# Filler matmuls on TensorE through the start-up phases (transposes, the continued-fraction scan, the first normalised transpose) of the decoder kernel

A Trainium2 kernel in raw Bass, reviewed for correctness before it was run.

## The reference

~~~python
import numpy as np
import jax
import jax.numpy as jnp
def _softmax(x, axis=-1):
    return jax.nn.softmax(x, axis=axis)
def _gelu(x):
    return jax.nn.gelu(x, approximate=True)
def _silu(x):
    return jax.nn.silu(x)
def _sigmoid(x):
    return jax.nn.sigmoid(x)
def _layernorm(x, axis=-1, eps=1e-05):
    m = jnp.mean(x, axis=axis, keepdims=True)
    v = jnp.var(x, axis=axis, keepdims=True)
    return (x - m) / jnp.sqrt(v + eps)
def _scatter_add(tgt, idx, src, axis=0):
    return tgt.at[idx].add(src)
def _segment_sum(src, seg, n):
    return jax.ops.segment_sum(src, seg, n)
kernel_name = 'mk_decoder_postln_d1_seqx_r8_62f7e4'
def setup_inputs(seed: int=0):
    np.random.seed(seed)
    _w = jnp.asarray
    def _rec_inputs():
        import jax
        import jax.numpy as jnp
        _rk = jax.random.key(seed)
        x = -0.0005847 + 1 * jax.random.normal(jax.random.fold_in(_rk, 1), (32, 128, 128), jnp.float32)
        _lenS = 128 - jax.random.randint(jax.random.fold_in(_rk, 7), (32,), 0, max(1, 128 // 4) + 1, jnp.int32)
        _lenS2 = 128 - jax.random.randint(jax.random.fold_in(_rk, 8), (32,), 0, max(1, 128 // 4) + 1, jnp.int32)
        _ctx_1024P = jax.random.normal(jax.random.fold_in(_rk, 11), (32, 16, 128), jnp.float32)
        _ctx_1024c = jax.random.dirichlet(jax.random.fold_in(_rk, 511), 0.3 * jnp.ones((16,), jnp.float32), (32, 128))
        _ctx_1024t = jnp.einsum('bsk,bkd->bsd', _ctx_1024c, _ctx_1024P)
        _ctx_1024t = _ctx_1024t * jax.lax.rsqrt(jnp.mean(jnp.square(_ctx_1024t)) + 1e-12) * 0.953939
        ctx_1024 = 2.81802e-05 + 1.00001 * (_ctx_1024t + 0.3 * jax.random.normal(jax.random.fold_in(_rk, 611), (32, 128, 128), jnp.float32))
        _validS = jnp.arange(128)[None, :] < _lenS[:, None]
        _validS2 = jnp.arange(128)[None, :] < _lenS2[:, None]
        _causal = jnp.tril(jnp.ones((128, 128), dtype=bool))
        mask_BxS2_ik1 = jnp.where(jnp.broadcast_to(_validS2[:, :], (32, 128)), 1, 0).astype(jnp.int32)
        return (x, ctx_1024, mask_BxS2_ik1)
    x, ctx_1024, mask_BxS2_ik1 = _rec_inputs()
    def _L0_attn_setup():
        import jax, jax.numpy as jnp
        import numpy as np
        B, N, D = (4, 256, 128)
        H, HD = (8, 64)
        FF = 512
        ETA = 0.1
        DT = 0.01
        GAMMA_FLOOR = 0.1
        EPS = 1e-05
        def layernorm(x, g, b):
            m = jnp.mean(x, -1, keepdims=True)
            v = jnp.var(x, -1, keepdims=True)
            return (x - m) * jax.lax.rsqrt(v + EPS) * g + b
        def _cf_scan(d):
            dT = jnp.swapaxes(d, 0, 1)
            def step(c, di):
                a = di - 1.0 / c
                return (a, a)
            _, rest = jax.lax.scan(step, dT[0], dT[1:])
            return jnp.swapaxes(jnp.concatenate([dT[:1], rest], 0), 0, 1)
        def bk_core_diag(V, gamma):
            d = jax.lax.complex(V + 2.0, -gamma)
            a = _cf_scan(d)
            b = _cf_scan(d[:, ::-1])[:, ::-1]
            G = 1.0 / (a + b - d)
            return jnp.stack([G.real, G.imag], axis=-1)
        def hebbian_scan(q, k, v, gamma):
            qT = jnp.transpose(q, (1, 0, 2, 3))
            kT = jnp.transpose(k, (1, 0, 2, 3))
            vT = jnp.transpose(v, (1, 0, 2, 3))
            gT = jnp.swapaxes(gamma, 0, 1)
            W0 = jnp.zeros((q.shape[0], H, HD, HD), dtype=q.dtype)
            def step(W, inp):
                q_t, k_t, v_t, g_t = inp
                decay = jnp.exp(-g_t * DT)[:, None, None, None]
                W = decay * W + ETA * (k_t[..., :, None] * v_t[..., None, :])
                o = jnp.einsum('bhd,bhde->bhe', q_t, W)
                return (W, o)
            _, outs = jax.lax.scan(step, W0, (qT, kT, vT, gT))
            return jnp.transpose(outs, (1, 0, 2, 3)).reshape(q.shape[0], q.shape[1], H * HD)
        key = jax.random.key(seed)
        ks = jax.random.split(key, 12)
        s = lambda fan: 1.0 / np.sqrt(fan)
        return {'x': jax.random.normal(ks[0], (B, N, D), jnp.float32), 'ln1_g': jnp.ones((D,), jnp.float32), 'ln1_b': jnp.zeros((D,), jnp.float32), 'ln2_g': jnp.ones((D,), jnp.float32), 'ln2_b': jnp.zeros((D,), jnp.float32), 'ln3_g': jnp.ones((D,), jnp.float32), 'ln3_b': jnp.zeros((D,), jnp.float32), 'w_pot': jax.random.normal(ks[1], (D, 2), jnp.float32) * s(D), 'b_pot': jnp.zeros((2,), jnp.float32), 'w_bk': jax.random.normal(ks[2], (2, D), jnp.float32) * s(2), 'b_bk': jnp.zeros((D,), jnp.float32), 'w_qkv': jax.random.normal(ks[3], (D, 3 * H * HD), jnp.float32) * s(D), 'b_qkv': jnp.zeros((3 * H * HD,), jnp.float32), 'w_out': jax.random.normal(ks[4], (H * HD, D), jnp.float32) * s(H * HD), 'b_out': jnp.zeros((D,), jnp.float32), 'w_ff1': jax.random.normal(ks[5], (D, FF), jnp.float32) * s(D), 'b_ff1': jnp.zeros((FF,), jnp.float32), 'w_ff2': jax.random.normal(ks[6], (FF, D), jnp.float32) * s(FF), 'b_ff2': jnp.zeros((D,), jnp.float32)}
    _L0_attn_all = _L0_attn_setup()
    _L0_attn_in = {k: v for k, v in _L0_attn_all.items() if k in ('ln1_g', 'ln1_b', 'ln2_g', 'ln2_b', 'ln3_g', 'ln3_b', 'w_pot', 'b_pot', 'w_bk', 'b_bk', 'w_qkv', 'b_qkv', 'w_out', 'b_out', 'w_ff1', 'b_ff1', 'w_ff2', 'b_ff2')}
    del _L0_attn_all
    def _L0_xattn_setup():
        import jax, jax.numpy as jnp
        import numpy as np
        DIM = 128
        NUM_HEADS = 16
        HEAD_DIM = DIM // NUM_HEADS
        SCALE = HEAD_DIM ** (-0.5)
        def _split_heads(x):
            B, L, _ = x.shape
            return x.reshape(B, L, NUM_HEADS, HEAD_DIM).transpose(0, 2, 1, 3)
        key = jax.random.key(seed)
        ks = jax.random.split(key, 12)
        B, Q, S = (4, 900, 512)
        inp = {'query_vectors': jax.random.normal(ks[0], (B, Q, DIM), jnp.float32), 'key_input_flatten': jax.random.normal(ks[1], (B, S, DIM), jnp.float32), 'value_input_flatten': jax.random.normal(ks[2], (B, S, DIM), jnp.float32), 'attention_mask': jax.random.randint(ks[3], (B, S), 0, 2, jnp.int32), 'Wq': jax.random.normal(ks[4], (DIM, DIM), jnp.float32) * 0.02, 'bq': jnp.zeros((DIM,), jnp.float32), 'Wk': jax.random.normal(ks[5], (DIM, DIM), jnp.float32) * 0.02, 'bk': jnp.zeros((DIM,), jnp.float32), 'Wv': jax.random.normal(ks[6], (DIM, DIM), jnp.float32) * 0.02, 'bv': jnp.zeros((DIM,), jnp.float32), 'Wo': jax.random.normal(ks[7], (DIM, DIM), jnp.float32) * 0.02, 'bo': jnp.zeros((DIM,), jnp.float32)}
        return inp
    _L0_xattn_all = _L0_xattn_setup()
    _L0_xattn_in = {k: v for k, v in _L0_xattn_all.items() if k in ('Wq', 'bq', 'Wk', 'bk', 'Wv', 'bv', 'Wo', 'bo')}
    del _L0_xattn_all
    def _L0_ffn_setup():
        import jax, jax.numpy as jnp
        import numpy as np
        B, S, H, M, E, K = (4, 256, 128, 512, 8, 2)
        key = jax.random.key(seed)
        ks = jax.random.split(key, 6)
        x = jax.random.normal(ks[0], (B, S, H), dtype=jnp.float32)
        Wr = jax.random.normal(ks[1], (E, H), dtype=jnp.float32) * (1.0 / np.sqrt(H))
        W1 = jax.random.normal(ks[2], (E, M, H), dtype=jnp.float32) * np.sqrt(2.0 / (H + M))
        b1 = jax.random.normal(ks[3], (E, M), dtype=jnp.float32) * 1e-06
        W2 = jax.random.normal(ks[4], (E, H, M), dtype=jnp.float32) * np.sqrt(2.0 / (H + M))
        b2 = jax.random.normal(ks[5], (E, H), dtype=jnp.float32) * 1e-06
        return {'x': x, 'Wr': Wr, 'W1': W1, 'b1': b1, 'W2': W2, 'b2': b2}
    _L0_ffn_all = _L0_ffn_setup()
    _L0_ffn_in = {k: v for k, v in _L0_ffn_all.items() if k in ('Wr', 'W1', 'b1', 'W2', 'b2')}
    del _L0_ffn_all
    return {'x': x, 'ctx_1024': ctx_1024, 'mask_BxS2_ik1': mask_BxS2_ik1, 'L0_attn_ln1_g': _L0_attn_in['ln1_g'], 'L0_attn_ln1_b': _L0_attn_in['ln1_b'], 'L0_attn_ln2_g': _L0_attn_in['ln2_g'], 'L0_attn_ln2_b': _L0_attn_in['ln2_b'], 'L0_attn_ln3_g': _L0_attn_in['ln3_g'], 'L0_attn_ln3_b': _L0_attn_in['ln3_b'], 'L0_attn_w_pot': _L0_attn_in['w_pot'], 'L0_attn_b_pot': _L0_attn_in['b_pot'], 'L0_attn_w_bk': _L0_attn_in['w_bk'], 'L0_attn_b_bk': _L0_attn_in['b_bk'], 'L0_attn_w_qkv': _L0_attn_in['w_qkv'], 'L0_attn_b_qkv': _L0_attn_in['b_qkv'], 'L0_attn_w_out': _L0_attn_in['w_out'], 'L0_attn_b_out': _L0_attn_in['b_out'], 'L0_attn_w_ff1': _L0_attn_in['w_ff1'], 'L0_attn_b_ff1': _L0_attn_in['b_ff1'], 'L0_attn_w_ff2': _L0_attn_in['w_ff2'], 'L0_attn_b_ff2': _L0_attn_in['b_ff2'], 'L0_xattn_Wq': _L0_xattn_in['Wq'], 'L0_xattn_bq': _L0_xattn_in['bq'], 'L0_xattn_Wk': _L0_xattn_in['Wk'], 'L0_xattn_bk': _L0_xattn_in['bk'], 'L0_xattn_Wv': _L0_xattn_in['Wv'], 'L0_xattn_bv': _L0_xattn_in['bv'], 'L0_xattn_Wo': _L0_xattn_in['Wo'], 'L0_xattn_bo': _L0_xattn_in['bo'], 'L0_ffn_Wr': _L0_ffn_in['Wr'], 'L0_ffn_W1': _L0_ffn_in['W1'], 'L0_ffn_b1': _L0_ffn_in['b1'], 'L0_ffn_W2': _L0_ffn_in['W2'], 'L0_ffn_b2': _L0_ffn_in['b2']}
def reference(x, ctx_1024, mask_BxS2_ik1, L0_attn_ln1_g, L0_attn_ln1_b, L0_attn_ln2_g, L0_attn_ln2_b, L0_attn_ln3_g, L0_attn_ln3_b, L0_attn_w_pot, L0_attn_b_pot, L0_attn_w_bk, L0_attn_b_bk, L0_attn_w_qkv, L0_attn_b_qkv, L0_attn_w_out, L0_attn_b_out, L0_attn_w_ff1, L0_attn_b_ff1, L0_attn_w_ff2, L0_attn_b_ff2, L0_xattn_Wq, L0_xattn_bq, L0_xattn_Wk, L0_xattn_bk, L0_xattn_Wv, L0_xattn_bv, L0_xattn_Wo, L0_xattn_bo, L0_ffn_Wr, L0_ffn_W1, L0_ffn_b1, L0_ffn_W2, L0_ffn_b2):
    import jax
    import jax.numpy as jnp
    def _L0_attn_ref(x, ln1_g, ln1_b, ln2_g, ln2_b, ln3_g, ln3_b, w_pot, b_pot, w_bk, b_bk, w_qkv, b_qkv, w_out, b_out, w_ff1, b_ff1, w_ff2, b_ff2):
        import jax, jax.numpy as jnp
        import numpy as np
        B, N, D = (4, 256, 128)
        H, HD = (8, 64)
        FF = 512
        ETA = 0.1
        DT = 0.01
        GAMMA_FLOOR = 0.1
        EPS = 1e-05
        def layernorm(x, g, b):
            m = jnp.mean(x, -1, keepdims=True)
            v = jnp.var(x, -1, keepdims=True)
            return (x - m) * jax.lax.rsqrt(v + EPS) * g + b
        def _cf_scan(d):
            dT = jnp.swapaxes(d, 0, 1)
            def step(c, di):
                a = di - 1.0 / c
                return (a, a)
            _, rest = jax.lax.scan(step, dT[0], dT[1:])
            return jnp.swapaxes(jnp.concatenate([dT[:1], rest], 0), 0, 1)
        def bk_core_diag(V, gamma):
            d = jax.lax.complex(V + 2.0, -gamma)
            a = _cf_scan(d)
            b = _cf_scan(d[:, ::-1])[:, ::-1]
            G = 1.0 / (a + b - d)
            return jnp.stack([G.real, G.imag], axis=-1)
        def hebbian_scan(q, k, v, gamma):
            qT = jnp.transpose(q, (1, 0, 2, 3))
            kT = jnp.transpose(k, (1, 0, 2, 3))
            vT = jnp.transpose(v, (1, 0, 2, 3))
            gT = jnp.swapaxes(gamma, 0, 1)
            W0 = jnp.zeros((q.shape[0], H, HD, HD), dtype=q.dtype)
            def step(W, inp):
                q_t, k_t, v_t, g_t = inp
                decay = jnp.exp(-g_t * DT)[:, None, None, None]
                W = decay * W + ETA * (k_t[..., :, None] * v_t[..., None, :])
                o = jnp.einsum('bhd,bhde->bhe', q_t, W)
                return (W, o)
            _, outs = jax.lax.scan(step, W0, (qT, kT, vT, gT))
            return jnp.transpose(outs, (1, 0, 2, 3)).reshape(q.shape[0], q.shape[1], H * HD)
        b, n, d = x.shape
        xn1 = layernorm(x, ln1_g, ln1_b)
        pot = xn1 @ w_pot + b_pot
        V = pot[..., 0]
        gamma = jax.nn.softplus(pot[..., 1]) + GAMMA_FLOOR
        bk_features = bk_core_diag(V, gamma)
        x = x + bk_features @ w_bk + b_bk
        xn2 = layernorm(x, ln2_g, ln2_b)
        qkv = (xn2 @ w_qkv + b_qkv).reshape(b, n, 3, H, HD)
        q, k, v = (qkv[:, :, 0], qkv[:, :, 1], qkv[:, :, 2])
        heb = hebbian_scan(q, k, v, gamma)
        x = x + heb @ w_out + b_out
        xn3 = layernorm(x, ln3_g, ln3_b)
        x = x + jax.nn.gelu(xn3 @ w_ff1 + b_ff1) @ w_ff2 + b_ff2
        return x
    def _L0_xattn_ref(query_vectors, key_input_flatten, value_input_flatten, attention_mask, Wq, bq, Wk, bk, Wv, bv, Wo, bo):
        import jax, jax.numpy as jnp
        import numpy as np
        DIM = 128
        NUM_HEADS = 16
        HEAD_DIM = DIM // NUM_HEADS
        SCALE = HEAD_DIM ** (-0.5)
        def _split_heads(x):
            B, L, _ = x.shape
            return x.reshape(B, L, NUM_HEADS, HEAD_DIM).transpose(0, 2, 1, 3)
        B, Q, D = query_vectors.shape
        q = _split_heads(query_vectors @ Wq.T + bq) * SCALE
        k = _split_heads(key_input_flatten @ Wk.T + bk)
        v = _split_heads(value_input_flatten @ Wv.T + bv)
        scores = jnp.einsum('bhqd,bhsd->bhqs', q, k)
        scores = scores + attention_mask.astype(scores.dtype)[:, None, None, :] * -100.0
        probs = jax.nn.softmax(scores, axis=-1)
        ctx = jnp.einsum('bhqs,bhsd->bhqd', probs, v)
        ctx = ctx.transpose(0, 2, 1, 3).reshape(B, Q, D)
        return ctx @ Wo.T + bo
    def _L0_ffn_ref(x, Wr, W1, b1, W2, b2):
        import jax, jax.numpy as jnp
        import numpy as np
        B, S, H, M, E, K = (4, 256, 128, 512, 8, 2)
        logits = jnp.einsum('bsh,eh->bse', x, Wr)
        probs = jax.nn.softmax(logits, axis=-1)
        top_v, top_i = jax.lax.top_k(probs, K)
        top_v = top_v / jnp.sum(top_v, axis=-1, keepdims=True)
        out = jnp.zeros_like(x)
        for e in range(E):
            w_e = jnp.sum(jnp.where(top_i == e, top_v, 0.0), axis=-1)
            h = jnp.einsum('bsh,mh->bsm', x, W1[e]) + b1[e]
            h = jax.nn.gelu(h, approximate=False)
            y = jnp.einsum('bsm,hm->bsh', h, W2[e]) + b2[e]
            out = out + y * w_e[..., None]
        return out
    x = _layernorm(x + _L0_attn_ref(x, L0_attn_ln1_g, L0_attn_ln1_b, L0_attn_ln2_g, L0_attn_ln2_b, L0_attn_ln3_g, L0_attn_ln3_b, L0_attn_w_pot, L0_attn_b_pot, L0_attn_w_bk, L0_attn_b_bk, L0_attn_w_qkv, L0_attn_b_qkv, L0_attn_w_out, L0_attn_b_out, L0_attn_w_ff1, L0_attn_b_ff1, L0_attn_w_ff2, L0_attn_b_ff2), axis=-1)
    x = _layernorm(x + _L0_xattn_ref(x, ctx_1024, ctx_1024, mask_BxS2_ik1, L0_xattn_Wq, L0_xattn_bq, L0_xattn_Wk, L0_xattn_bk, L0_xattn_Wv, L0_xattn_bv, L0_xattn_Wo, L0_xattn_bo), axis=-1)
    x = _layernorm(x + _L0_ffn_ref(x, L0_ffn_Wr, L0_ffn_W1, L0_ffn_b1, L0_ffn_W2, L0_ffn_b2), axis=-1)
    return x
_drawn_inputs = setup_inputs
def setup_inputs(seed=0):
    import zlib
    import numpy as np
    out = dict(_drawn_inputs(seed))
    spreads = {'L0_attn_ln1_g': (1.0, 0.2),
     'L0_attn_ln1_b': (0.0, 0.1),
     'L0_attn_ln2_g': (1.0, 0.2),
     'L0_attn_ln2_b': (0.0, 0.1),
     'L0_attn_ln3_g': (1.0, 0.2),
     'L0_attn_ln3_b': (0.0, 0.268),
     'L0_attn_b_pot': (0.0, 0.1),
     'L0_attn_b_bk': (0.0, 0.1),
     'L0_attn_b_qkv': (0.0, 0.1),
     'L0_attn_b_out': (0.0, 0.1),
     'L0_attn_b_ff1': (0.0, 0.27),
     'L0_attn_b_ff2': (0.0, 0.1),
     'L0_xattn_bq': (0.0, 0.8),
     'L0_xattn_bk': (0.0, 2.0),
     'L0_xattn_bv': (0.0, 0.1),
     'L0_xattn_bo': (0.0, 0.1)}
    factors = {'L0_xattn_Wq': 7.667, 'L0_xattn_Wk': 7.659, 'L0_ffn_b1': 64.0, 'L0_ffn_b2': 64.0}
    for name, (base, spread) in spreads.items():
        noise = np.random.default_rng([zlib.crc32(name.encode()), seed]).standard_normal(out[name].shape)
        drawn = base * np.exp(spread * noise) if base else spread * noise
        out[name] = jnp.asarray(drawn.astype(out[name].dtype))
    for name, factor in factors.items():
        out[name] = (out[name] * factor).astype(out[name].dtype)
    return out
~~~

## The kernel before

This version passed the check below.

Parts that the change does not touch are left out, as marked.

~~~python
from contextlib import ExitStack
import numpy as np
import concourse.bass as bass
from concourse import mybir
F32 = mybir.dt.float32
BF16 = mybir.dt.bfloat16
U32 = mybir.dt.uint32
F32R = mybir.dt.float32r
I32 = mybir.dt.int32
ALU = mybir.AluOpType
ACT = mybir.ActivationFunctionType
AX = mybir.AxisListType
P = 128
SEQS = 32
T = 4
G = SEQS // T
GT = T * P
HEADS, HD = 8, 64
PAIRS = HEADS // 2
XH, XD = 16, 8
XC = XH // 4
FF = 512
FC = FF // P
EXP = 8
TOPK = 2
TILES = SEQS * TOPK + EXP
UNROLL = 4
ROWS = 12
RW = P + 4
HOME, GATE, OWN = P, P + 1, P + 2
PADS = EXP + TILES - SEQS * TOPK
REGION = (SEQS + TILES - SEQS * TOPK + 1) * P
ETA, DT, GAMMA_FLOOR, EPS = 0.1, 0.01, 0.1, 1e-5
XSCALE = XD ** -0.5
MASKED = -100.0
CL = 8
CN = P // CL
FAR = 1.0e5
AHEAD = (["decay", "xh2T"] + [f"{n}{p}" for p in range(PAIRS) for n in ("q", "k")]
# ... lines 40 to 46 left out
JOBS = (
# ... lines 48 to 54 left out
NB = 8
BANK = dict(zip(JOBS, map(int, ("20174523061505462136103254236140537621075432105671430567346021753416752013456214"
                            "17245062176306451735204"))))
NTH = {name: sum(BANK[m] == BANK[name] for m in JOBS[:n]) for n, name in enumerate(JOBS)}
PER_GROUP = [sum(1 for b in BANK.values() if b == n) for n in range(NB)]
BANK_FIRST = {name: n % NB for n, name in enumerate(AHEAD)}
BANK_FIRST.update((name, BANK[name]) for name in ("kf", "cv", "xh3T"))
NTH_FIRST = {name: sum(BANK_FIRST[m] == BANK_FIRST[name] for m in AHEAD[:n]) for n, name in enumerate(AHEAD)}
def bank_of(g, name):
    return (BANK_FIRST if g is None else BANK)[name]
FIRST = [sum(BANK_FIRST[m] == n for m in AHEAD) for n in range(NB)]
def bass_decoder(nc, A):
    ctx = ExitStack()
    with ctx:
        def sb(name, shape, dt=F32):
            return ctx.enter_context(nc.sbuf_tensor(name, shape, dt))
        def sem(name):
            return ctx.enter_context(nc.semaphore(name))
        bank = [ctx.enter_context(nc.psum_tensor(f"bank{n}", [P, 512], F32)) for n in range(NB)]
# ... lines 74 to 152 left out
        Y = sb("Y", [2 * SEQS, CL + 2, 2, 2, CN])
# ... lines 154 to 156 left out
        C = sb("C", [2 * SEQS, CN, 2, 2, 4])
        Cs = sb("Cs", [2 * SEQS, CN, 16])
        cmax, crec = sb("cmax", [2 * SEQS, CN]), sb("crec", [2 * SEQS, CN])
        S = sb("S", [2 * SEQS, CN + 1, 4])
# ... lines 161 to 163 left out
        Z = sb("Z", [2 * SEQS, CL + 1, 4, CN])
# ... lines 165 to 272 left out
        sum_ready, bn_ready, mv_ready, vare_ready, rstd_ready, xn_ready = (
            [sem(f"{name}{n}") for n in range(4)]
            for name in ("sum_ready", "bn_ready", "mv_ready", "vare_ready", "rstd_ready", "xn_ready"))
        w2_loaded = sem("w2_loaded")
        x1b_ready, xf_ready, xsum_ready, xab_ready = (
# ... lines 278 to 301 left out
        own_ready, y_drained = sem("own_ready"), sem("y_drained")
        LN3, LN2, LNA, LNB = range(4)
        xs = nc.dram_tensor("expert_in", (EXP * REGION + GT * TOPK, RW), F32, kind="Internal").ap()
        ys = nc.dram_tensor("expert_out", (SEQS * P * TOPK + PADS * P, P), F32, kind="Internal").ap()
        def nth(g, name):
            b = bank_of(g, name)
            return NTH_FIRST[name] if g is None else g * PER_GROUP[b] + (FIRST[b] + NTH[name])
        def take(pe, g, name):
            b = bank_of(g, name)
            pe.wait_ge(free[b], nth(g, name) + 1)
# ... lines 312 to 333 left out
        PRE_LOADS = [
# ... lines 335 to 338 left out
        LOADS = [
# ... lines 340 to 361 left out
        EXPERT_LOADS = [
# ... lines 363 to 366 left out
        def _(sp):
            for q in range(4):
                sp.dma_start(x_all[:, 8 * q:8 * q + 8, :],
                             A["x"][:, 8 * q:8 * q + 8, :]).then_inc(x_loaded[q], 16)
            for dst, src in LOADS:
                sp.dma_start(dst, src).then_inc(weights_loaded, 16)
            def load_mask(at):
                sp.dma_start(mask_i[0:P:32, :], A["mask"][:, bass.ds(at, GT)].broadcast_to([4, GT])
# ... lines 375 to 419 left out
        def _(act):
            act.dma_start(ident[:, :], A["ident"]).then_inc(ident_loaded, 16)
            for dst, src in PRE_LOADS:
                act.dma_start(dst, src).then_inc(pre_loaded, 16)
            for n in range(G):
                act.wait_ge(xT_turned, n + 1)
# ... lines 426 to 434 left out
            act.wait_ge(weights_loaded, 16 * len(LOADS))
            for dst, src in EXPERT_LOADS:
                act.dma_start(dst, src).then_inc(experts_loaded, 16)
            act.wait_ge(bias_ready, 4)
            act.wait_ge(folded, 12)
            def drain(g, name, dst, func=ACT.Copy, bias=None, scale=1.0, src=None):
                b = filled(act, g, name)
                src_ap = b[:, :] if src is None else src(b)
                kw = {} if bias is None else {"bias": bias}
                nc.scalar.activation(dst, src_ap, func, scale=scale, **kw).then_inc(free[bank_of(g, name)], 1)
# ... lines 445 to 465 left out
            def context_values(g):
                drain(g, "cv", vpad[:, :, :, 0:XD].rearrange("p t h d -> p (t h) d"),
                      src=lambda b: b[:, :].rearrange("p (n d) -> p n d", d=XD))
            act.wait_ge(green_ready, 1)
            drain(None, "decay", decay[:, :, :].rearrange("p t n -> p (t n)"), ACT.Exp, scale=-DT)
            drain(None, "xh2T", xqT[:, :])
            for p in range(PAIRS):
                queries(None, p)
# ... lines 474 to 478 left out
            with act.Fori(0, G) as g:
# ... lines 480 to 484 left out
                for c in range(FC):
                    drain(g, f"ff1c{c}", hT[:, c, :], ACT.Gelu_apprx_tanh, bias=bg_ff1[:, c:c + 1])
                drain(g, "xh2T", xqT[:, :])
                for c in range(XC):
                    placed_keys(g, c)
# ... lines 490 to 552 left out
        def _(pool):
            nc.gpsimd.memset(ones[:, :], 1.0).then_inc(ones_ready, 1)
            nc.gpsimd.memset(mean_w[:, :], 1.0 / P).then_inc(ones_ready, 1)
            nc.gpsimd.memset(minus_half[:, :], -0.5).then_inc(pool_const, 1)
            nc.gpsimd.memset(Y[:, 0:2, :, :, :], 0.0).then_inc(pool_const, 1)
# ... lines 558 to 579 left out
            pool.wait_ge(weights_loaded, 16 * len(LOADS))
            nc.gpsimd.tensor_scalar(lnb_cols[:, 1, :], ones[:, :], ln2_b[:, 0:1], None, ALU.mult
                                    ).then_inc(cols_ready, 1)
            nc.gpsimd.tensor_scalar(lnb_cols[:, 2, :], ones[:, :], bv_col[:, 0:1], None, ALU.mult
                                    ).then_inc(cols_ready, 1)
            nc.gpsimd.tensor_scalar(w_out[:, :, :], w_out[:, :, :], ETA, None, ALU.mult).then_inc(folded, 1)
# ... lines 586 to 599 left out
            pool.wait_ge(gamma_ready, 1)
            def ln_scale(stage, k, t, n=1):
                last = ln_nth(k, t + n)
                pool.wait_ge(mv_ready[stage], last)
                pool.sem_inc(pool_held, 1)
                nc.gpsimd.tensor_scalar(vare[stage][:, t:t + n], mv[stage][:, t:t + n, 1], EPS, None, ALU.add
                                        ).then_inc(vare_ready[stage], n)
                pool.wait_ge(vare_ready[stage], last)
                nc.gpsimd.tensor_tensor(rstd[stage][:, t:t + n], vare[stage][:, t:t + n], minus_half[:, 0:n],
                                        ALU.pow).then_inc(rstd_ready[stage], n)
            def first_sum_in(k):
                nc.gpsimd.tensor_tensor(
# ... lines 612 to 621 left out
            def heb_residual(k, first=False):
                pool.wait_ge(sum_ready[LN2], ln_nth(k, T))
                if not first:
                    pool.wait_ge(sum_ready[LN3], ln_nth(k, 0))
                pool.sem_inc(pool_held, 1)
                nc.gpsimd.tensor_tensor(
# ... lines 628 to 633 left out
            def group_sum(k):
                pool.wait_ge(xf_ready, k + 1)
                pool.wait_ge(sum_ready[LN3], ln_nth(k, T))
                pool.sem_inc(pool_held, 1)
                nc.gpsimd.tensor_tensor(xsum[:, :, :], xf[:, :, :], xheb[:, :, :], ALU.add
# ... lines 639 to 651 left out
            for t in range(T):
                ln_scale(LN2, 0, t)
            pool.wait_ge(xn_ready[LN2], T)
            heb_residual(0, True)
            ff_residual(0)
# ... lines 657 to 660 left out
            group_sum(0)
            ln_scale(LN2, 1, 0, T)
            heb_residual(1)
            with pool.Fori(0, G) as g:
# ... lines 665 to 670 left out
                ln_scale(LNA, g, 3)
                ln_scale(LN2, g + 2, 0, T)
                row_out(1)
                pool.wait_ge(xn_ready[LNA], ln_nth(g, T - 1) + 1)
# ... lines 675 to 721 left out
        def _(dve):
            nc.vector.memset(gamma[:, SEQS:], 0.0).then_inc(scan_link, 1)
            nc.vector.memset(green[:, :, SEQS:], 0.0).then_inc(scan_link, 1)
            def first_stats(q):
                dve.wait_ge(x_loaded[q], 16)
# ... lines 727 to 734 left out
            dve.wait_ge(pre_loaded, 16 * len(PRE_LOADS))
            dve.wait_ge(ones_ready, 2)
            nc.vector.tensor_scalar(w_potg[:, :], w_pot[:, :], ln1_g[:, 0:1], None, ALU.mult
                                    ).then_inc(wpotg_ready, 1)
            nc.vector.tensor_scalar(lnb_cols[:, 0, :], ones[:, :], ln1_b[:, 0:1], None, ALU.mult
                                    ).then_inc(lnb_ready, 1)
            first_moments(0)
# ... lines 742 to 774 left out
            def link(ins):
                links[0] += 1
                ins.then_inc(scan_link, 1)
                dve.wait_ge(scan_link, links[0])
            def side(ins):
                links[0] += 1
                ins.then_inc(scan_link, 1)
            dve.wait_ge(drow_mm, 1)
            rows = 2 * SEQS
            link(nc.vector.tensor_copy(d_row[:, :, :].rearrange("p a n -> p (a n)"), bank[5][0:rows, 0:2 * P]))
            side(nc.vector.tensor_scalar(di_sign[:, 0, :], d_row[:, 1, :], -1.0, None, ALU.mult))
            link(nc.vector.tensor_copy(di_sign[:, 1, :], d_row[:, 1, :]))
            dre = d_row[:, 0, :].rearrange("p (c j) -> p c j", j=CL)
            dim = di_sign[:, :, :].rearrange("p a (c j) -> p a c j", j=CL)
            for j in range(CL):
                y1 = Y[:, j + 1, :, :, :]
                side(nc.vector.tensor_tensor(
                    Ya[:, :, :, :].rearrange("p a b c -> p (a b) c"), y1.rearrange("p a b c -> p (a b) c"),
                    dre[:, :, j].unsqueeze(1).broadcast_to([rows, 4, CN]), ALU.mult))
                link(nc.vector.tensor_tensor(
                    Yb[:, :, :, :], y1[:, :, ::-1, :],
                    dim[:, :, :, j].unsqueeze(1).broadcast_to([rows, 2, 2, CN]), ALU.mult))
                link(nc.vector.tensor_tensor(Yc[:, :, :, :], Ya[:, :, :, :], Y[:, j, :, :, :], ALU.subtract))
                link(nc.vector.tensor_tensor(Y[:, j + 2, :, :, :], Yc[:, :, :, :], Yb[:, :, :, :], ALU.add))
            for out_j in range(2):
                yj = Y[:, CL + out_j, :, :, :]
                for out_r, in_r, part, sign in ((0, 0, 0, 1.0), (0, 1, 1, -1.0), (1, 0, 1, 1.0), (1, 1, 0, 1.0)):
                    side(nc.vector.tensor_scalar(
                        C[:, :, out_j, out_r, in_r:in_r + 3:2].rearrange("p c a -> p a c"),
                        yj[:, :, part, :], sign, None, ALU.mult))
            dve.wait_ge(scan_link, links[0])
            Cf = C[:, :, :, :, :].rearrange("p c a b n -> p c (a b n)")
            link(nc.vector.tensor_reduce(cmax[:, :], Cf, AX.X, ALU.max, apply_absolute_value=True))
            link(nc.vector.reciprocal(crec[:, :], cmax[:, :]))
            link(nc.vector.tensor_tensor(Cs[:, :, :], Cf, crec[:, :].unsqueeze(2).broadcast_to([rows, CN, 16]),
                                         ALU.mult))
            for c in range(CN - 1):
                link(nc.vector.tensor_tensor(
                    Sp[:, :, :], Cs[:, c, :].rearrange("p (o n) -> p o n", o=4),
                    S[:, c, :].unsqueeze(1).broadcast_to([rows, 4, 4]), ALU.mult))
                link(nc.vector.tensor_reduce(S[:, c + 1, :], Sp[:, :, :], AX.X, ALU.add))
            Sc = S[:, 0:CN, :].rearrange("p c (a b) -> p a b c", a=2)
            side(nc.vector.tensor_copy(Sa[:, :, 0, :], Sc[:, :, 0, :]))
            side(nc.vector.tensor_scalar(Sa[:, :, 1, :], Sc[:, :, 1, :], -1.0, None, ALU.mult))
            side(nc.vector.tensor_copy(Sb[:, :, 0, :], Sc[:, :, 1, :]))
            link(nc.vector.tensor_copy(Sb[:, :, 1, :], Sc[:, :, 0, :]))
            Yf = Y[:, 1:CL + 2, :, :, :].rearrange("p j a b c -> p j (a b c)")
            for Sx, Zx, Px in ((Sa, Z, Pr), (Sb, Zb, Pi)):
                link(nc.vector.tensor_tensor(
                    Zx[:, :, :, :].rearrange("p j n c -> p j (n c)"), Yf,
                    Sx[:, :, :, :].rearrange("p a b c -> p (a b c)").unsqueeze(1).broadcast_to(
                        [rows, CL + 1, 4 * CN]), ALU.mult))
                link(nc.vector.tensor_reduce(Px[:, :, :].rearrange("p c j -> p j c"),
                                             Zx[:, :, :, :].rearrange("p j n c -> p j c n"), AX.X, ALU.add))
            pr1, pi1 = Pr[:, :, 1:CL + 1], Pi[:, :, 1:CL + 1]
            pr0, pi0 = Pr[:, :, 0:CL], Pi[:, :, 0:CL]
            def v3(buf):
                return buf[:, :].rearrange("p (c j) -> p c j", j=CL)
            side(nc.vector.tensor_tensor(v3(ra), pr0, pr0, ALU.mult))
            link(nc.vector.tensor_tensor(v3(rb), pi0, pi0, ALU.mult))
# ... lines 835 to 864 left out
            nc.vector.scalar_tensor_tensor(out=green[:, 1, 0:SEQS], in0=den[:, 1, :], scalar=-1.0,
                                           in1=gb[:, :], op0=ALU.mult, op1=ALU.mult).then_inc(green_ready, 1)
            def ln_stats(stage, k, t, src):
                dve.wait_ge(sum_ready[stage], ln_nth(k, t) + 1)
                nc.vector.bn_stats(stats[stage][:, t, :], src).then_inc(bn_ready[stage], 1)
            def ln_moments(stage, k, t):
                dve.wait_ge(bn_ready[stage], ln_nth(k, t) + 1)
                dve.sem_inc(dve_held, 1)
                nc.vector.bn_aggr(mv[stage][:, t, :], stats[stage][:, t, :]).then_inc(mv_ready[stage], 1)
            def ln_apply(stage, k, t, src, dst):
                dve.wait_ge(rstd_ready[stage], ln_nth(k, t) + 1)
                nc.vector.tensor_scalar(dst, src, mv[stage][:, t, 0:1], rstd[stage][:, t:t + 1], ALU.subtract,
                                        ALU.mult).then_inc(xn_ready[stage], 1)
            def first_sums(k):
                dve.wait_ge(xbk_ready, k + 1)
                for t in range(T):
                    nc.vector.scalar_tensor_tensor(
                        out=x1[:, t, :], in0=w_bk_bc[:, 0, :], scalar=green[:, 0, bass.ds(k * T + t, 1)],
                        in1=xbk[:, t, :], op0=ALU.mult, op1=ALU.add).then_inc(x1_part, 1)
                for t in range(T + 2):
                    if t < T:
                        dve.wait_ge(x1_part, k * T + t + 1)
                        nc.vector.scalar_tensor_tensor(
                            out=x1[:, t, :], in0=w_bk_bc[:, 1, :], scalar=green[:, 1, bass.ds(k * T + t, 1)],
                            in1=x1[:, t, :], op0=ALU.mult, op1=ALU.add).then_inc(sum_ready[LN2], 1)
                    if 0 <= t - 1 < T:
                        ln_stats(LN2, k, t - 1, x1[:, t - 1, :])
                    if 0 <= t - 2 < T:
                        ln_moments(LN2, k, t - 2)
            def first_norm(k):
                for t in range(T):
                    ln_apply(LN2, k, t, x1[:, t, :], xn2[:, t, :])
            def keys(g, p):
                b = filled(dve, g, f"k{p}")
# ... lines 899 to 927 left out
            def heb_sum(g, k, t):
# ... lines 929 to 933 left out
                drained(dve, g, f"wo{t}")
                dve.sem_inc(sum_ready[LN3], 1)
                ln_stats(LN3, k, t, xheb[:, t, :])
                ln_moments(LN3, k, t)
# ... lines 938 to 954 left out
            first_sums(1)
            drained(dve, None, "xh2T")
            first_norm(1)
            with dve.Fori(0, G) as g:
                def residual(name, dst, other):
                    b = filled(dve, g, name)
                    nc.vector.tensor_tensor(dst, b[:, 0:P], other, ALU.add).then_inc(free[bank_of(g, name)], 1)
                def residual_stats(stage, name, t, src):
                    drained(dve, g, name)
                    dve.sem_inc(sum_ready[stage], 1)
                    ln_stats(stage, g, t, src)
                def maxima(t):
                    for i in range(4):
# ... lines 968 to 992 left out
                def next_norm():
                    drained(dve, g, "xh2T")
                    first_norm(g + 2)
                dve.wait_ge(xsum_ready, g + 1)
# ... lines 997 to 1150 left out
                nc.vector.tensor_tensor(ysb[j % UNROLL], bank[4 + j % 2][:, 0:P],
                                        b2_bc[:, bass.ds(e, 1), :].rearrange("p a n -> p (a n)"), ALU.add
                                        ).then_inc(y_drained, 1)
            def weighed(j):
                dve.wait_ge(own_ready, j + 1 + UNROLL)
                dve.wait_ge(y_drained, j + 1 + 2)
                nc.vector.scalar_tensor_tensor(
                    out=ysb[j % UNROLL], in0=ysb[j % UNROLL], scalar=tag[j % ROWS][:, GATE - P:GATE - P + 1],
                    in1=own[j % UNROLL], op0=ALU.mult, op1=ALU.add).then_inc(y_added, 1)
            dve.wait_ge(table_ready, 1)
            dve.wait_ge(experts_loaded, 16 * len(EXPERT_LOADS))
            experts = [expert_of(0), expert_of(1)]
            weights(0, experts[0])
            weights(1, experts[1])
            turned_rows(0)
            turned_rows(1)
            for j in range(TILES):
                if j + 2 < TILES:
                    turned_rows(j + 2)
                    experts.append(expert_of(j + 2))
                    weights(j + 2, experts[j + 2])
                results(j, experts[j])
                weighed(j)
            def combine(g):
                m = g % 4
                dve.wait_ge(y_back[g], 16)
                if g >= 4:
                    dve.wait_ge(outc_ready, g - 3)
                    dve.sem_inc(dve_held, 1)
                nc.vector.tensor_tensor(acc[m][:, :, :], two_rows[g][:, :, 0, :], two_rows[g][:, :, 1, :], ALU.add
                                        ).then_inc(combined, 1)
                dve.wait_ge(combined, g + 1)
                dve.sem_inc(dve_held, 1)
                for t in range(T):
                    nc.vector.bn_stats(stats[0][:, t, :], acc[m][:, t, :]).then_inc(bnc_ready, 1)
                for t in range(T):
                    dve.wait_ge(bnc_ready, g * T + t + 1)
                    dve.sem_inc(dve_held, 1)
                    nc.vector.bn_aggr(mvc[m][:, t, :], stats[0][:, t, :]).then_inc(mvc_ready, 1)
            dve.wait_ge(x1b_ready, G + 2)
            for g in range(G):
                combine(g)
        @block.tensor
        def _(pe):
            mm = nc.tensor.matmul
            def turn_x(n):
                if n % 2 == 0:
                    pe.wait_ge(x_loaded[n // 2], 16)
                if n >= 2:
                    pe.wait_ge(xT_copied, n - 1)
                for t in range(T):
                    ins = nc.tensor.transpose(bank[n % 2][:, t * P:(t + 1) * P], x_all[:, n * T + t, :], ident[:, :])
                ins.then_inc(xT_turned, 1)
            def potentials(n):
                pe.wait_ge(xT_copied, n + 1)
                for t in range(T):
                    s = n * T + t
                    ins = mm(bank[4][:, 2 * s:2 * s + 2], xT[n % 2][:, t * P:(t + 1) * P], w_potc[:, :],
                             start=True, stop=True)
                ins.then_inc(zpos_mm, 1)
            pe.wait_ge(ident_loaded, 16)
            turn_x(0)
            turn_x(1)
            pe.wait_ge(pre_loaded, 16 * len(PRE_LOADS))
            pe.wait_ge(ones_ready, 2)
            pe.wait_ge(wpotg_ready, 1)
            mm(bank[2][:, 0:2], mean_w[:, :], w_potg[:, :], start=True, stop=True).then_inc(wmean_mm, 1)
            pe.wait_ge(lnb_ready, 1)
            mm(bank[3][:, 0:2], lnb_cols[:, 0, :], w_pot[:, :], start=True, stop=False)
            mm(bank[3][:, 0:2], ones[0:1, :], b_pot[:, :], start=False, stop=True).then_inc(potbias_mm, 1)
            pe.wait_ge(wpotc_ready, 1)
            for n in range(G):
                potentials(n)
                if n + 2 < G:
                    turn_x(n + 2)
            pe.wait_ge(zlink, 4)
            for part in range(2):
                for way, perm in enumerate((ident, antid)):
                    last = mm(bank[5][SEQS * way:SEQS * way + SEQS, P * part:P * part + P],
                              diag[:, part, :], perm[:, :], start=True, stop=True)
            last.then_inc(drow_mm, 1)
            pe.wait_ge(weights_loaded, 16 * len(LOADS))
            for j in range(2 * PAIRS):
                last = mm(bank[7][:, j:j + 1], w_qkv[:, j * P:(j + 1) * P], ln2_b[:, :], start=True, stop=True)
            last.then_inc(bias_mm, 1)
            pe.wait_ge(cols_ready, 2)
            mm(bank[2][:, :], lnb_cols[:, 1, :], w_qkv[:, 2 * FF:3 * FF], start=True, stop=False)
            mm(bank[2][:, :], ones[0:1, :], b_v_row[:, :], start=False, stop=True).then_inc(bias_mm, 1)
            for j in range(FC):
                last = mm(bank[3][:, j:j + 1], w_ff1[:, j * P:(j + 1) * P], ln3_b[:, :], start=True, stop=True)
            last.then_inc(bias_mm, 1)
            mm(bank[4][:, 0:P], lnb_cols[:, 2, :], wo_t[:, :], start=True, stop=False)
            mm(bank[4][:, 0:P], ones[0:1, :], bo_row[:, :], start=False, stop=True).then_inc(bias_mm, 1)
            pe.wait_ge(frac_ready, 1)
            for part in range(2):
                o = bank[6][:, SEQS * part:SEQS * part + SEQS]
                mm(o, frac[0:2 * SEQS, part, :], fold_id[:, :], start=True, stop=False)
                last = mm(o, d_row[0:SEQS, part, :], neg_id[:, :], start=False, stop=True)
            last.then_inc(den_mm, 1)
            pe.wait_ge(bias_ready, 4)
            pe.wait_ge(folded, 12)
            for b in range(NB):
                pe.sem_inc(free[b], 1)
            def done(g, ins, name):
                ins.then_inc(full[bank_of(g, name)], 1)
            def tile(t):
                return slice(t * P, (t + 1) * P)
            def spin(b, n, first=0):
                for _ in range(n):
                    mm(b[:, tile(first).start:], ident_b[:, :],
                       future_b[:, :].unsqueeze(1).broadcast_to([P, T - first, P]), start=True, stop=True)
            def turn(g, name, stage, k, src, spins=(0, 0, 0, 0)):
                b = take(pe, g, name)
                for t in range(T):
                    spin(b, spins[t], t)
                    pe.wait_ge(xn_ready[stage], ln_nth(k, t) + 1)
                    ins = nc.tensor.transpose(b[:, tile(t)], src[:, t, :], ident[:, :])
                done(g, ins, name)
            def wide(g, name, lhsT, rhs):
                b = take(pe, g, name)
                done(g, mm(b[:, :], lhsT, rhs, start=True, stop=True), name)
            def decays(g, k):
                pe.wait_ge(cumg_ready, k + 1)
                b = take(pe, g, "decay")
                mm(b[:, :], after[:, :], cumg[:, :, :].rearrange("p t n -> p (t n)"), start=True, stop=True)
                for t in range(T):
                    ins = mm(b[:, tile(t)], ident_b[:, :], future_b[:, :], start=False,
                             stop=True, skip_group_check=True)
                done(g, ins, "decay")
            def queries(g, p):
                if p == 0:
                    drained(pe, g, "xh2T")
                wide(g, f"q{p}", w_qkv[:, tile(p)], xqT[:, :])
            def keys(g, p):
                wide(g, f"k{p}", w_qkv[:, FF + p * P:FF + (p + 1) * P], xqT[:, :])
            def values(g, t):
                wide(g, f"v{t}", xqT[:, tile(t)], w_qkv[:, 2 * FF:3 * FF])
            def all_drained(g, names):
                order = NTH_FIRST if g is None else NTH
                for name in names:
                    if not any(bank_of(g, m) == bank_of(g, name) and order[m] > order[name] for m in names):
                        drained(pe, g, name)
            def scores(g, t):
                if t == 0:
                    all_drained(g, [f"{n}{p}" for p in range(PAIRS) for n in ("q", "k")])
                halves = [take(pe, g, f"at{t}r{r}") for r in range(2)]
                for p in range(PAIRS):
                    for r in range(2):
                        rows = slice(HD * r, HD * r + HD)
                        ins = mm(halves[r][:, tile(p)], kT[rows, p, tile(t)], qT[rows, p, tile(t)],
                                 start=True, stop=True)
                        if p == PAIRS - 1:
                            done(g, ins, f"at{t}r{r}")
            def context_keys(g, k):
                pe.wait_ge(ctx_loaded, k * 16 + 16)
                wide(g, "kf", wk_t[:, :], ctxT[:, :])
            def context_values(g):
                b = take(pe, g, "cv")
                for t in range(T):
                    ins = mm(b[:, tile(t)], ctxT[:, tile(t)], wv_t[:, :], start=True, stop=True)
                done(g, ins, "cv")
            def place_keys(g):
                settled(pe, g, "kf")
                pe.wait_ge(maskb_ready, g + 1)
                b = [take(pe, g, f"ks{c}") for c in range(XC)]
                for part, rows in enumerate((high, low)):
                    for c in range(XC):
                        r = slice(32 * c, 32 * c + 32)
                        mm(b[c][:, :], place_r[r, 2 + part, :], rows[r, :], start=(part == 0), stop=False)
                for c in range(XC):
                    r = slice(32 * c, 32 * c + 1)
                    done(g, mm(b[c][:, :], pos_only_b[r, :], mask_b[r, :], start=False, stop=True), f"ks{c}")
            def place_queries(g):
                drained(pe, g, "qf")
                b = [take(pe, g, f"qs{c}") for c in range(XC)]
                for part, rows in enumerate((high, low)):
                    for c in range(XC):
                        r = slice(32 * c, 32 * c + 32)
                        ins = mm(b[c][:, :], place_r[r, part, :], rows[r, :], start=(part == 0), stop=(part == 1))
                        if part == 1:
                            done(g, ins, f"qs{c}")
            def weigh(g, t):
                drained(pe, g, f"v{t}")
                for r in range(2):
                    drained(pe, g, f"at{t}r{r}")
                b = take(pe, g, f"hpv{t}")
                for p in range(PAIRS):
                    for r in range(2):
                        h = 2 * p + r
                        ins = mm(b[HD * r:HD * r + HD, tile(p)], v_sb[:, t, h * HD:(h + 1) * HD],
                                 at[t % 2][:, r, p, :], start=True, stop=True)
                done(g, ins, f"hpv{t}")
            def heb_out(g, t):
                drained(pe, g, f"hpv{t}")
                b = take(pe, g, f"wo{t}")
                for p in range(PAIRS):
                    ins = mm(b[:, 0:P], hebT[t % 2][:, p, :], w_out[:, p, :], start=(p == 0),
                             stop=(p == PAIRS - 1))
                done(g, ins, f"wo{t}")
            decays(None, 0)
            turn(None, "xh2T", LN2, 0, xn2)
            for p in range(PAIRS):
                queries(None, p)
                keys(None, p)
            for t in range(T):
                values(None, t)
            scores(None, 0)
            scores(None, 1)
            weigh(None, 0)
            scores(None, 2)
            weigh(None, 1)
            heb_out(None, 0)
            scores(None, 3)
            weigh(None, 2)
            heb_out(None, 1)
            weigh(None, 3)
            heb_out(None, 2)
            heb_out(None, 3)
            context_keys(None, 0)
            context_values(None)
            turn(None, "xh3T", LN3, 0, xn)
            with pe.Fori(0, G) as g:
                def max_scores(t):
                    b = [take(pe, g, f"mx{t}i{i}") for i in range(4)]
                    if t == 0:
                        all_drained(g, [f"{n}{c}" for n in ("ks", "qs") for c in range(XC)])
                    for c in range(XC):
                        for i in range(4):
                            rows = slice(32 * i, 32 * i + 32)
                            ins = mm(b[i][:, tile(c)], qr[rows, c, tile(t)], kr[rows, c, tile(t)],
                                     start=True, stop=True)
                            if c == XC - 1:
                                done(g, ins, f"mx{t}i{i}")
                def turn_max(t):
                    b = take(pe, g, f"mT{t}")
                    for i in range(4):
                        drained(pe, g, f"mx{t}i{i}")
                    done(g, nc.tensor.transpose(b[:, 0:P], negmax[t % 2][:, :, :].rearrange("p i n -> p (i n)"),
                                             ident[:, :]), f"mT{t}")
                def key_scores(t):
                    b = [take(pe, g, f"st{t}i{i}") for i in range(4)]
                    drained(pe, g, f"mT{t}")
                    for c in range(XC):
                        for i in range(4):
                            rows = slice(32 * i, 32 * i + 32)
                            ins = mm(b[i][:, tile(c)], kr[rows, c, tile(t)], qm[t % 2][rows, c, :],
# ... lines 1397 to 1399 left out
                def attend(t):
                    b = take(pe, g, f"xpv{t}")
                    if t == 0:
                        settled(pe, g, "cv")
# ... lines 1404 to 1410 left out
                def turn_context(t):
                    drained(pe, g, f"xpv{t}")
                    b = take(pe, g, f"ctT{t}")
                    for c in range(XC):
                        ins = nc.tensor.transpose(b[:, tile(c)], cT[t % 2][:, c, :], ident[:, :])
                    done(g, ins, f"ctT{t}")
                settled(pe, g, "xh3T")
                for c in range(FC):
                    wide(g, f"ff1c{c}", w_ff1[:, tile(c)], xnT[:, :])
                turn(g, "xh2T", LN2, g + 1, xn2)
                place_keys(g)
                for t in range(T):
                    b = take(pe, g, f"ff2t{t}")
                    for c in range(FC):
                        if t == 0:
# ... lines 1426 to 1430 left out
                queries(g, 0)
                turn(g, "xaT", LNA, g, xa)
                keys(g, 0)
                queries(g, 1)
# ... lines 1435 to 1472 left out
                scores(g, 3)
                b = take(pe, g, "cxT")
                for t in range(T):
                    drained(pe, g, f"ctT{t}")
# ... lines 1477 to 1480 left out
                for t in range(T):
                    b = take(pe, g, f"xo{t}")
                    done(g, mm(b[:, 0:P], cxT[:, tile(t)], wo_t[:, :], start=True, stop=True), f"xo{t}")
                heb_out(g, 1)
                weigh(g, 2)
                weigh(g, 3)
                heb_out(g, 2)
                turn(g, "xbT", LNB, g, xb)
                heb_out(g, 3)
                b = take(pe, g, "rl")
                drained(pe, g, "xbT")
                for t in range(T):
# ... lines 1493 to 1495 left out
                context_values(g)
                turn(g, "xh3T", LN3, g + 1, xn, (6, 0, 0, 0))
                b = take(pe, g, "rank")
                pe.wait_ge(chosen_ready, g + 1)
                mm(b[:, 0:T * EXP], tri_b[:, :], chosen[:, :, :].rearrange("p t e -> p (t e)"), start=True,
# ... lines 1501 to 1547 left out
def host_layout(inp):
# ... lines 1549 to 1564 left out
    return {
# ... lines 1566 to 1576 left out
        "fold_id": c(np.tile(np.eye(SEQS, dtype=np.float32), (2, 1))),
# ... lines 1578 to 1603 left out
def kernel(**inputs):
# ... lines 1605 to 1608 left out
    A = {k[3:]: nc.dram_tensor(k, v.shape, mybir.dt.from_np(v.dtype), kind="ExternalInput").ap()
         for k, v in arrays.items()}
    A["out"] = nc.dram_tensor("out", (P, SEQS, P), F32, kind="ExternalOutput").ap()
# ... lines 1612 to 1615 left out
~~~

## The change

The change keeps the TensorE clock warm through the prologue, where the engine otherwise idles behind loads and behind VectorE's scan. A helper `fill` issues throwaway fp32 matmuls of `mean_w` by `ones` into bank 7: seven before the first transposes, one after each group of potentials, and two at every second `scan_link` step in the later half of the scan. Before the first `xh2T` transpose, the existing `spin` matmuls run in the bank already taken for it, paced by `x1_part` and `sum_ready[LN2]`. `turn` gains an optional bank argument so that the bank can be taken early.

~~~diff
--- before.py
+++ after.py
@@ -1192,8 +1192,11 @@
                 combine(g)
         @block.tensor
         def _(pe):
             mm = nc.tensor.matmul
+            def fill(n):
+                for _ in range(n):
+                    mm(bank[7][:, 0:P], mean_w[:, :], ones[:, :], start=True, stop=True)
             def turn_x(n):
                 if n % 2 == 0:
                     pe.wait_ge(x_loaded[n // 2], 16)
                 if n >= 2:
@@ -1207,8 +1210,11 @@
                     s = n * T + t
                     ins = mm(bank[4][:, 2 * s:2 * s + 2], xT[n % 2][:, t * P:(t + 1) * P], w_potc[:, :],
                              start=True, stop=True)
                 ins.then_inc(zpos_mm, 1)
+                fill(1)
+            pe.wait_ge(ones_ready, 2)
+            fill(7)
             pe.wait_ge(ident_loaded, 16)
             turn_x(0)
             turn_x(1)
             pe.wait_ge(pre_loaded, 16 * len(PRE_LOADS))
@@ -1240,8 +1246,13 @@
                 last = mm(bank[3][:, j:j + 1], w_ff1[:, j * P:(j + 1) * P], ln3_b[:, :], start=True, stop=True)
             last.then_inc(bias_mm, 1)
             mm(bank[4][:, 0:P], lnb_cols[:, 2, :], wo_t[:, :], start=True, stop=False)
             mm(bank[4][:, 0:P], ones[0:1, :], bo_row[:, :], start=False, stop=True).then_inc(bias_mm, 1)
+            chunks_at = 2 + 3 + 4 * CL + 8 + 3
+            scan_end = chunks_at + 2 * (CN - 1) + 4 + 4 + 4 + 8
+            for n in range(chunks_at + CN, scan_end, 2):
+                pe.wait_ge(scan_link, n)
+                fill(2)
             pe.wait_ge(frac_ready, 1)
             for part in range(2):
                 o = bank[6][:, SEQS * part:SEQS * part + SEQS]
                 mm(o, frac[0:2 * SEQS, part, :], fold_id[:, :], start=True, stop=False)
@@ -1258,10 +1269,10 @@
             def spin(b, n, first=0):
                 for _ in range(n):
                     mm(b[:, tile(first).start:], ident_b[:, :],
                        future_b[:, :].unsqueeze(1).broadcast_to([P, T - first, P]), start=True, stop=True)
-            def turn(g, name, stage, k, src, spins=(0, 0, 0, 0)):
-                b = take(pe, g, name)
+            def turn(g, name, stage, k, src, spins=(0, 0, 0, 0), b=None):
+                b = b or take(pe, g, name)
                 for t in range(T):
                     spin(b, spins[t], t)
                     pe.wait_ge(xn_ready[stage], ln_nth(k, t) + 1)
                     ins = nc.tensor.transpose(b[:, tile(t)], src[:, t, :], ident[:, :])
@@ -1347,9 +1358,16 @@
                     ins = mm(b[:, 0:P], hebT[t % 2][:, p, :], w_out[:, p, :], start=(p == 0),
                              stop=(p == PAIRS - 1))
                 done(g, ins, f"wo{t}")
             decays(None, 0)
-            turn(None, "xh2T", LN2, 0, xn2)
+            b = take(pe, None, "xh2T")
+            pe.wait_ge(x1_part, 2)
+            spin(b, 6)
+            pe.wait_ge(sum_ready[LN2], 1)
+            spin(b, 6)
+            pe.wait_ge(sum_ready[LN2], T)
+            spin(b, 6)
+            turn(None, "xh2T", LN2, 0, xn2, (0, 3, 3, 3), b)
             for p in range(PAIRS):
                 queries(None, p)
                 keys(None, p)
             for t in range(T):
~~~

## The check

The check is the build for the chip, then a run in the instruction-level simulator with its race detector on. The run must end, and the outputs must be finite and agree with the reference within bounds. The ways it can end:

A. it passes
B. a data race: two accesses to the same memory (SBUF, PSUM or DRAM) that nothing orders, a PSUM bank conflict among them
C. a semaphore race: a wait that different increments can meet, or an increment or clear that is not ordered with a wait and can change what the wait sees
D. deadlock or hang: instructions wait on each other for ever, whether the build finds the cycle, the simulator stops, or the run times out
E. NaN or inf turns up in an output or on the way
F. wrong values: finite, but they differ from the reference by more than the check allows
G. a read of memory that was never written or still holds another tile's data, or an access out of bounds
H. the build refuses the kernel: no space, an operand or instruction that the hardware rules do not allow, or a check of the builder such as low-precision accumulation
I. the chip stops the program with an error

## The review, before the run

**Early fills.** `pe.wait_ge(ones_ready, 2)` covers both Pool memsets, so `ones` and `mean_w` are written before use. Both are [P, P] fp32, and the output is 128 columns of one bank. In the visible code nothing uses bank 7 before the bias matmuls, and PE writes land in order. The fill in `potentials` follows the `zpos_mm` increment and touches another bank. Safe.

**Scan counts.** The two memsets give 2, `d_row` and `di_sign` 3, the recurrence 4·8 = 32, `C` 8, and the reduce, reciprocal and `Cs` 3. So `chunks_at` = 48. The chunk loop adds 2·15 = 30 (78), `Sa`/`Sb` 4 (82), and `Z`/`Pr`/`Pi` 4 (86). `scan_end` is 98, so the waits are 64, 66, …, 96.

The scan must raise `scan_link` by at least 10 more after 86, before VectorE waits on `den_mm`. The visible `ra` and `rb` give 2. A sum, a reciprocal, four products and two sums bring it to 96, with `frac` on top. The margin is thin but plausible; falling short would be a deadlock. Only VectorE is seen raising this semaphore, in order, so the waits are not ambiguous.

**Spins before `xh2T`.** `take(pe, None, "xh2T")` gives bank 1, whose last early reader was ACT's xT copy, and `potentials` waited for that through `xT_copied`. `ident_b` and `future_b` were already used by `decays`. `x1_part` ≥ 2 and `sum_ready[LN2]` ≥ 1 and ≥ 4 all come from `first_sums(0)`. That precedes the `xn_ready` which `turn` already awaited, so no new cycle appears. `spin(b, 3, t)` starts at column 128·t, so finished transposes keep their data. `b or take(...)` only needs the tensor handle to be truthy.

**Bank 7 after the bias matmuls: least trust.** PE writes live results there: `mm(bank[7][:, j:j+1], w_qkv[...], ln2_b[:, :], start=True, stop=True)` for j = 0..7, signalled by `bias_mm`. The new loop then runs `fill(2)` on `bank[7][:, 0:P]`. Those columns include 0..7, and each element becomes the sum of 128 products of 1/128 and 1, which is 1.0.

The only wait showing that the bias has been taken out is `pe.wait_ge(bias_ready, 4)`, and it still stands after the `den_mm` matmuls. Nothing in the fill loop waits for it.

Who reads bank 7? The Trainium skill's PSUM page rules out GpSimd and DMA. ACT's visible stream goes from the `weights_loaded` wait and the expert DMAs straight to `act.wait_ge(bias_ready, 4)`, so ACT is a consumer. The nine hidden lines before that fit the xT copies and the softplus. That leaves VectorE.

Its stream from `dve.wait_ge(drow_mm, 1)` to `rb` is shown whole and has no bias read. Reading before that point would stall the scan on weights that PE awaits only after `drow_mm`. The natural place is the hidden stretch after `rb`, around `frac_ready`, while VectorE waits for `den_mm`.

There the fills wait only for `scan_link` up to 96. The VectorE read waits for `bias_mm`, signalled before the fills. No edge runs from the last fill to the read, nor from the read to the fills. That is an unordered PE write and VectorE read of the same bytes in the same bank. If the read instead came after `den_mm`, it would be ordered but would return 1.0 as the query and key biases, so wrong values.

The change passes only if the hidden lines empty bank 7 before the scan. A free bank (0 or 1) or a wait on `bias_ready` before the fills would remove the doubt.

**Numerics.** Filler results are finite and meant to be unread.

Chances: A 0.23, B 0.57, C 0.02, D 0.06, E 0.01, F 0.08, G 0.01, H 0.02, I 0.00.

Forecast: B

## The result

The version failed with a data race.

~~~text
PsumBankConflict: PSUM bank conflict (core 0): DVE READ(bank7) and the earlier PE WRITE(bank7) both use PSUM bank 7, partitions 0-31, and nothing orders them: the earlier instruction is PE instruction #136 and engine DVE is only synchronized with PE instructions through #94. Two engines may not access one 2048-byte PSUM bank within the same 32-partition quadrant at the same time, reads included and whether or not their bytes overlap (here partitions 0-127 on PE and 0-127 on DVE): the bank is one single-ported RAM per partition and the hardware does not arbitrate. On trn2 the NEFF runs to completion and NRT reports TRAINIUM_NC_ERROR_TYPE_PSUM_COLLISION (NRT_EXEC_COMPLETED_WITH_ERR, code 1004), a colliding read can return corrupted data and a colliding Activation or DVE write is mostly dropped; measured for every pairing of a PE write, an Activation read or write and a DVE read or write in one block, clean across quadrants and across banks. Order the two with a semaphore wait, or put them on different banks. (neuron-cc's scheduler fences such pairs, in a pass concourse does not run; Tile serializes the accesses to each PSUM bank.)
Prior Instruction I-6834 :  PE Matmult out=[dt.float32@bank7_set:[[512, 128], [1, 128]]] in=[dt.float32@ones_set:[[128, 128], [1, 128]], dt.float32@mean_w_set:[[128, 128], [1, 128]]] start_tensor_calc=True stop_tensor_calc=True tile_size=(128, 128) tile_position=(0, 0) 
Current Instruction I-3412 : DVE TensorTensor wait:S[bias_mm]>=1 out=[dt.float32@bg_qk_set:[[8, 128], [1, 8]]] in=[dt.float32@bank7_set:[[512, 128], [1, 8]], dt.float32@b_qk_set:[[8, 128], [1, 8]]] op=AluOpType.add  update:S[bias_ready]++1
~~~

## The repair

A later version passed the same check. Against the failing version:

~~~diff
--- before.py
+++ after.py
@@ -1187,21 +1187,21 @@
                     dve.wait_ge(bnc_ready, g * T + t + 1)
                     dve.sem_inc(dve_held, 1)
                     nc.vector.bn_aggr(mvc[m][:, t, :], stats[0][:, t, :]).then_inc(mvc_ready, 1)
             dve.wait_ge(x1b_ready, G + 2)
             for g in range(G):
                 combine(g)
         @block.tensor
         def _(pe):
             mm = nc.tensor.matmul
-            def fill(n):
+            def fill(n, b=7):
                 for _ in range(n):
-                    mm(bank[7][:, 0:P], mean_w[:, :], ones[:, :], start=True, stop=True)
+                    mm(bank[b][:, 0:P], mean_w[:, :], ones[:, :], start=True, stop=True)
             def turn_x(n):
                 if n % 2 == 0:
                     pe.wait_ge(x_loaded[n // 2], 16)
                 if n >= 2:
                     pe.wait_ge(xT_copied, n - 1)
                 for t in range(T):
                     ins = nc.tensor.transpose(bank[n % 2][:, t * P:(t + 1) * P], x_all[:, n * T + t, :], ident[:, :])
                 ins.then_inc(xT_turned, 1)
             def potentials(n):
@@ -1245,19 +1245,19 @@
             for j in range(FC):
                 last = mm(bank[3][:, j:j + 1], w_ff1[:, j * P:(j + 1) * P], ln3_b[:, :], start=True, stop=True)
             last.then_inc(bias_mm, 1)
             mm(bank[4][:, 0:P], lnb_cols[:, 2, :], wo_t[:, :], start=True, stop=False)
             mm(bank[4][:, 0:P], ones[0:1, :], bo_row[:, :], start=False, stop=True).then_inc(bias_mm, 1)
             chunks_at = 2 + 3 + 4 * CL + 8 + 3
             scan_end = chunks_at + 2 * (CN - 1) + 4 + 4 + 4 + 8
             for n in range(chunks_at + CN, scan_end, 2):
                 pe.wait_ge(scan_link, n)
-                fill(2)
+                fill(2, 1)
             pe.wait_ge(frac_ready, 1)
             for part in range(2):
                 o = bank[6][:, SEQS * part:SEQS * part + SEQS]
                 mm(o, frac[0:2 * SEQS, part, :], fold_id[:, :], start=True, stop=False)
                 last = mm(o, d_row[0:SEQS, part, :], neg_id[:, :], start=False, stop=True)
             last.then_inc(den_mm, 1)
             pe.wait_ge(bias_ready, 4)
             pe.wait_ge(folded, 12)
             for b in range(NB):
~~~

## Which parts matter

Each of these was run through the same check:

- only the part of the repair at lines 1196 to 1198 (from `def fill(n):`) of the failing version: failed with a data race, as before

## Why

The fault is the bank that the filler writes during the scan. Just before, PE puts live results in bank 7: `last = mm(bank[7][:, j:j + 1], w_qkv[:, j * P:(j + 1) * P], ln2_b[:, :], start=True, stop=True)` for j = 0 to 7, and signals them with `bias_mm`. The new loop then calls `fill(2)`, which writes `bank[7][:, 0:P]`. Those columns include 0 to 7.

The message names the consumer: a DVE TensorTensor that reads bank 7, columns 0 to 7, and writes `bg_qk`, under `wait:S[bias_mm]>=1`. That wait covers only the first increment of `bias_mm`.

The tool's numbers come out if PE's matmuls and transposes are counted in code order from 1:

- The seven opening fills reach 7, and `turn_x(0)` and `turn_x(1)` reach 15.
- The mean matmul reaches 16, and the two bank 3 matmuls reach 18.
- Eight `potentials` groups of four matmuls and one fill reach 58, and six more `turn_x` calls reach 82.
- Four `drow_mm` matmuls reach 86, and the eight bank 7 bias matmuls reach 94.

So #94 is the matmul that carries the first `bias_mm` increment, and DVE is synchronised exactly that far.

After it come two matmuls in bank 2, four in bank 3 and two in bank 4, which reach 102. The loop then waits for 64, 66, …, 96, that is 17 trips of two fills, which reach 136. So #136 is the second fill of the trip with n = 96.

That trip needs `scan_link` at 96, and every visible increment of `scan_link` comes from DVE. The tool calls the fill the earlier access. So the read lies after the 96th increment in DVE's stream, in the lines left out. No semaphore runs from a fill of this loop to the read, or from the read to a fill of this loop.

This is more than a collision in one bank. Each fill element is 128 products of 1/128 and 1, or 1.0, and it replaces the bias results before they are read. An edge that merely put the read after the fills would quiet the race and hand DVE 1.0 in place of the products with `ln2_b`.

The line that repairs it is `fill(2, 1)`. It sends the scan's filler to bank 1. `potentials` waits on `xT_copied` for every earlier transpose, so the copies out of bank 1 are done. Its next user is the `xh2T` turn, whose PE writes follow in program order and overwrite it. This is a cure: the biases stay in bank 7 until DVE reads them, and the later version passes.

The parameter `b=7` and the use of `bank[b]` only make that call possible. With them alone every call still writes bank 7, and the run failed with the race as before. The call line without the parameter was not run; it would pass two arguments to a function that takes one.

The fills at the start and in `potentials` stay in bank 7 in the version that passes. They precede #94 in PE order, and the bias matmuls overwrite the columns that are read. The spins before `xh2T` and the new argument of `turn` also stay and are not involved.

The evidence does not show the exact place of the DVE read, nor the output values that the failing version would have given.

## On a chip

Very probably it fails there too. The Trainium skill's PSUM page says that a PE write and a VectorE access to one bank and quadrant at the same time raise an error that ends the run with status 1004, and that the read can return wrong data. Even with no overlap in time, the code has fills overwrite the products with `ln2_b` with 1.0, so the query and key biases would very probably be wrong; no chip run is shown.

## The review in hindsight

The review was right in letter and in place. The deciding step was to note that bank 7 holds live results and that `pe.wait_ge(bias_ready, 4)` stands only after the fill loop. It then used the fully visible scan on VectorE to place the read after `rb`. The count of waits, 64 to 96, also agrees with the tool's #136.

One suggestion was weak. The review wrote that "a wait on `bias_ready` before the fills would remove the doubt". Its own argument put the read after the scan's visible part, so that wait would hold every fill until most or all of the scan was over and defeat the filler. It could also hang if any of the four `bias_ready` increments comes after DVE's wait for `den_mm`, which was not checked. The other suggestion, bank 0 or 1, is what the repair did.

A small imprecision: it said the biases themselves would be 1.0. The message shows an add of `b_qk`, so the result would be 1.0 plus `b_qk`.

The run also settles the review's doubt about a deadlock in the loop: the last trip's fills were issued, so `scan_link` reached 96.

## What to carry to other kernels

A throwaway matmul is still a write to PSUM. Before giving filler a bank, list what that bank holds at that moment and find the wait that proves its last reader is finished; the producer's own signal does not prove it. One helper used in several phases needs this check for each call: here the same bank was safe before the bias matmuls and unsafe after them. An edge that orders a read after the overwrite removes the race report but not the lost data.
